# A change to a kernel

A Trainium2 kernel in Tile for eight cores. Each change is traced through the code before it is run; then its result is given, and at the end why.

## The inputs

From the reference program:

~~~python
kernel_name = 'mk_macaron_d1_jaxref_r2_a7ff87'
~~~

The reference program's inputs, by name, type and shape, before any split over the cores:

~~~text
L0_attn_x: bfloat16 [1, 4096, 1024]
L0_attn_W_in: bfloat16 [2048, 1024]
L0_attn_conv_w: bfloat16 [1024, 4]
L0_attn_conv_b: bfloat16 [1024]
L0_attn_W_xproj: bfloat16 [96, 1024]
L0_attn_W_dt: bfloat16 [1024, 64]
L0_attn_b_dt: bfloat16 [1024]
L0_attn_A_log: bfloat16 [1024, 16]
L0_attn_Dskip: bfloat16 [1024]
L0_attn_W_out: bfloat16 [1024, 1024]
L0_ffn_weight: bfloat16 [1024, 1024]
L0_ffn_bias: bfloat16 [1024]
~~~

## The kernel

This version passes the check below. Lines that stand in the diff are not repeated here, as marked.

~~~python
# ... lines 1 to 12 stand in the diff
ALU = mybir.AluOpType
AF = mybir.ActivationFunctionType
AX = mybir.AxisListType
P = 128
D = 1024
KB = D // P
NST = 16
NCH = 4
CT = 1024
GROUP = [list(range(8))]
LN_EPS = 1e-5
W_EPS = 1e-10
# ... lines 25 to 30 stand in the diff
        "L0_attn_W_dt": (ch, None),
        "L0_attn_b_dt": (ch,),
        "L0_attn_A_log": (ch, None),
        "L0_attn_Dskip": (ch,),
    }
def kernel(tc, ins, outs):
    nc = tc.nc
    ins = {k: v[tuple(slice(None) for _ in v.shape)] for k, v in ins.items()}
    outs = [o[tuple(slice(None) for _ in o.shape)] for o in outs]
    pid = nc.sync.partition_id()
# ... lines 41 to 84 stand in the diff
            if w == 1:
# ... lines 86 to 402 stand in the diff
~~~

## The check

Each version is built for the chip and then run in the instruction-level simulator with its race detector on. The run must end, and the outputs must be finite and agree with the reference within bounds. A version can fail by a data race, a semaphore race, a deadlock, NaN or inf, wrong values, a read of memory that it has not written, or a refusal by the build. The simulator fills memory that was never written with NaN and refuses most reads of bytes that still belong to an earlier tile. Tile gives a tile its slot at its first write; tiles of one tag take their slots in the order in which the code first writes them, while other ready work may be reordered; a deadlock over slots is found when the kernel is built.

## Change 1, to the kernel above

~~~diff
--- before.py
+++ after.py
@@ -1,12 +1,8 @@
+from contextlib import ExitStack
 import concourse.bass as bass
 import concourse.tile as tile
 from concourse import mybir
 from concourse.masks import make_identity
-from concourse.kernels.custom_comms.mesh import (
-    tile_mesh_allgather_device,
-    tile_mesh_reducescatter_device,
-    tile_mesh_alltoall_device,
-)
 F32 = mybir.dt.float32
 BF16 = mybir.dt.bfloat16
 F16 = mybir.dt.float16
@@ -25,6 +21,9 @@
 def input_shard_spec():
     ch = ("core_a", "core_b", "hbm")
     return {
+        "L0_attn_W_in": (None, ch),
+        "L0_attn_W_out": (None, ch),
+        "L0_ffn_weight": (None, ch),
         "L0_attn_conv_w": (ch, None),
         "L0_attn_conv_b": (ch,),
         "L0_attn_W_xproj": (None, ch),
@@ -41,44 +40,130 @@
     x_d = ins["L0_attn_x"].rearrange("a t d -> (a t) d")
     out_d = outs[0].rearrange("a t d -> (a t) d")
     bc_d = [nc.dram_tensor(f"bc_scratch{c}", [96, CT], F16) for c in range(NCH)]
-    from contextlib import ExitStack
     with ExitStack() as es:
         const = es.enter_context(tc.tile_pool(name="const", bufs=1))
         work = es.enter_context(tc.tile_pool(name="work", bufs=2))
         stage = es.enter_context(tc.tile_pool(name="stage", bufs=4))
         scanp = es.enter_context(tc.tile_pool(name="scanp", bufs=3))
-        bcp = es.enter_context(tc.tile_pool(name="bcp", bufs=4))
-        psw = es.enter_context(tc.tile_pool(name="psw", bufs=6, space=bass.MemoryType.PSUM))
+        bcp = es.enter_context(tc.tile_pool(name="bcp", bufs=2))
+        psw = es.enter_context(tc.tile_pool(name="psw", bufs=2, space=bass.MemoryType.PSUM))
         psy = es.enter_context(tc.tile_pool(name="psy", bufs=1, space=bass.MemoryType.PSUM))
-        flip = [0]
-        def evac(out, in_):
-            flip[0] ^= 1
-            if flip[0]:
-                nc.scalar.copy(out, in_)
-            else:
-                nc.vector.tensor_copy(out, in_)
-        xt = []
-        t0 = stage.tile([P, D], BF16, name="xt", bufs=4)
-        nc.sync.dma_start(t0[:], x_d[bass.ds(pid * P, P), :])
-        xt.append(t0)
-        wfs = [bcp.tile([P, 4, D], BF16, name=f"wf{i}", tag="bc") for i in range(2)]
-        w_d = ins["L0_ffn_weight"].rearrange("(b p) i -> p b i", p=P)
-        for b in range(0, KB, 2):
-            nc.sync.dma_start(wfs[b // 4][:, b % 4 : b % 4 + 2, :], w_d[:, b : b + 2, :])
+        es.enter_context(tc.manual_schedule())
+        def bank(tag, shape=(P, 512), dtp=F32):
+            return psw.tile(list(shape), dtp, name="ps_" + tag, tag=tag)
+        open_now = [0]
+        def collective(shared_outs, body, shared_ins=(), sems=1, stream=None, gap=1):
+            while open_now[0]:
+                yield
+            open_now[0] = 1
+            with tc.collective(
+                replica_groups=GROUP, shared_outs=shared_outs, shared_ins=list(shared_ins), sems=sems, stream=stream
+            ) as cc:
+                for _ in range(gap):
+                    yield
+                body(cc)
+            open_now[0] = 0
+            yield
+        def a2a(out, in_, out_sync=None):
+            def body(cc):
+                inc = cc.remote_dma_broadcast_einops(
+                    out, in_, remote_sem=cc.sems[0], rearrange="R P S F -> S P R F"
+                )
+                cc.wait_inc(cc.sems[0], inc, acquire=[out])
+            return collective([out], body)
+        def allgather(out, in_, stream=None):
+            def body(cc):
+                inc = cc.remote_dma_broadcast_einops(
+                    out, in_, remote_sem=cc.sems[0], repeat="R P F -> S P R F"
+                )
+                cc.wait_inc(cc.sems[0], inc, acquire=[out])
+            return collective([out], body, stream=stream)
+        def drain(*gens):
+            for g in gens:
+                for _ in g:
+                    pass
+        wfn = bcp.tile([P, KB, P], BF16, name="wfn", tag="cc")
+        nc.sync.dma_start(wfn[:], ins["L0_ffn_weight"].rearrange("(b p) i -> p b i", p=P))
+        xt = [stage.tile([P, D], BF16, name="xt") for _ in range(NCH)]
+        nc.sync.dma_start(xt[0][:], x_d[bass.ds(pid * P, P), :])
+        winn = bcp.tile([P, 2 * KB, P], BF16, name="winn", tag="bb")
+        w_in = ins["L0_attn_W_in"].rearrange("(b p) i -> p b i", p=P)
+        nc.sync.dma_start(winn[:, 0:KB, :], w_in[:, 0:KB, :])
+        nc.sync.dma_start(winn[:, KB:, :], w_in[:, KB:, :])
+        won = bcp.tile([P, KB, P], BF16, name="won", tag="cc")
+        nc.sync.dma_start(won[:], ins["L0_attn_W_out"].rearrange("(b p) i -> p b i", p=P))
         for c in range(1, NCH):
-            t = stage.tile([P, D], BF16, name="xt", bufs=4)
-            nc.sync.dma_start(t[:], x_d[bass.ds(pid * P + c * CT, P), :])
-            xt.append(t)
+            nc.sync.dma_start(xt[c][:], x_d[bass.ds(pid * P + c * CT, P), :])
         ident = const.tile([P, P], BF16, name="ident")
         make_identity(nc, ident[:])
-        ident16 = const.tile([P, P], F16, name="ident16")
-        nc.vector.tensor_copy(ident16[:], ident[:])
-        nident = const.tile([P, P], BF16, name="nident")
-        nc.vector.tensor_scalar_mul(nident[:], ident[:], -1.0)
         ones = const.tile([P, P], F32, name="ones")
         nc.vector.memset(ones[:], 1.0)
         mhalf = const.tile([P, 1], F32, name="mhalf")
         nc.vector.memset(mhalf[:], -0.5)
+        ident16 = const.tile([P, P], F16, name="ident16")
+        nc.vector.tensor_copy(ident16[:], ident[:])
+        acc = const.tile([P, 1], F32, name="acc")
+        nc.vector.tensor_reduce(acc[:], wfn[:], axis=AX.XY, op=ALU.add, apply_absolute_value=True)
+        accs = const.tile([P, 8, 1], F32, name="accs")
+        drain(allgather(accs[:], acc[:]))
+        def norm(halves, scale_ap, name, dtp, tag):
+            st = work.tile([P, 2, 6], F32, name="st")
+            for h in range(2):
+                nc.vector.bn_stats(st[:, h, :], halves[h])
+            mv = work.tile([P, 2], F32, name="mv")
+            nc.vector.bn_aggr(mv[:], st[:])
+            rs = work.tile([P, 1], F32, name="rs")
+            nc.vector.tensor_scalar(rs[:], mv[:, 1:2], LN_EPS, None, ALU.add)
+            nc.gpsimd.tensor_tensor(rs[:], rs[:], mhalf[:], ALU.pow)
+            yield
+            if scale_ap is not None:
+                nc.vector.tensor_scalar(rs[:], rs[:], scale_ap, None, ALU.mult)
+            xn = work.tile([P, D], dtp, name="xn", bufs=1)
+            for h in range(2):
+                nc.vector.tensor_scalar(
+                    xn[:, h * 512 : h * 512 + 512], halves[h], mv[:, 0:1], rs[:], ALU.subtract, ALU.mult
+                )
+            yield
+            pt = bank(tag, (P, KB, P), dtp)
+            idt = ident if dtp == BF16 else ident16
+            for j in range(KB):
+                nc.tensor.transpose(pt[:, j, :], xn[:, j * P : j * P + P], idt[:])
+            yield
+            xnT = work.tile([P, KB, P], dtp, name=name)
+            nc.scalar.copy(xnT[:], pt[:])
+            return xnT
+        wfT = const.tile([P, KB, D], BF16, name="wfT")
+        winu = const.tile([P, KB, D], BF16, name="winu")
+        winz = const.tile([P, KB, D], BF16, name="winz")
+        woutT = const.tile([P, KB, D], BF16, name="woutT")
+        def transpose_shard(src, tag):
+            pt = bank("pb", (P, KB, P), BF16)
+            for j in range(KB):
+                nc.tensor.transpose(pt[:, j, :], src[:, j, :], ident[:])
+            sh_t = work.tile([P, D], BF16, name="wsh", tag=tag, bufs=1)
+            nc.scalar.copy(sh_t[:], pt[:].rearrange("p b i -> p (b i)"))
+            return sh_t
+        accp = bank("pc")
+        nc.tensor.matmul(accp[:, :8], ones[:], accs[:, :, 0], start=True, stop=True)
+        tot = const.tile([P, 1], F32, name="tot")
+        nc.vector.tensor_reduce(tot[:], accp[:, :8], axis=AX.X, op=ALU.add)
+        th = const.tile([P, 1], F32, name="th")
+        nc.vector.tensor_scalar(th[:], tot[:], 1.0 / (D * D), W_EPS, ALU.mult, ALU.add)
+        nth = const.tile([P, 1], F32, name="nth")
+        nc.vector.tensor_scalar_mul(nth[:], th[:], -0.5)
+        nc.vector.tensor_scalar_mul(th[:], th[:], 0.5)
+        tern = work.tile([P, KB, P], BF16, name="tern", tag="xnT")
+        tl = work.tile([P, KB, P], BF16, name="tl", tag="x1nT")
+        nc.vector.tensor_scalar(tl[:], wfn[:], nth[:], None, ALU.is_lt)
+        for h in range(2):
+            sl = slice(h * 4, h * 4 + 4)
+            nc.vector.scalar_tensor_tensor(tern[:, sl, :], wfn[:, sl, :], th[:, 0:1], tl[:, sl, :], ALU.is_gt, ALU.subtract)
+        sh = const.tile([P, 1], F32, name="sh")
+        nc.vector.tensor_scalar_mul(sh[:], tot[:], 0.5 / (D * D))
+        wsh = transpose_shard(tern, "x2")
+        drain(allgather(wfT[:], wsh[:], stream="w"))
+        wsh = transpose_shard(winn[:, 0:KB, :], "o")
+        drain(allgather(winu[:], wsh[:], stream="w"))
         def load_col(name, key, w=1):
             raw = const.tile([P, w], BF16, name=name + "_r")
             src = ins[key]
@@ -86,317 +171,311 @@
                 src = src.unsqueeze(1)
             nc.scalar.dma_start(raw[:], src)
             f = const.tile([P, w], F32, name=name)
-            nc.vector.tensor_copy(f[:], raw[:])
-            return f
-        cw = load_col("cw", "L0_attn_conv_w", 4)
-        cb = load_col("cb", "L0_attn_conv_b")
-        bdt = load_col("bdt", "L0_attn_b_dt")
-        alog = load_col("alog", "L0_attn_A_log", NST)
-        dsk = load_col("dsk", "L0_attn_Dskip")
-        amat = const.tile([P, NST], F32, name="amat")
-        nc.scalar.activation(amat[:], alog[:], AF.Exp)
-        nc.vector.tensor_scalar_mul(amat[:], amat[:], -1.0)
-        cdiag = const.tile([P, 4, P], BF16, name="cdiag")
-        for k in range(4):
-            nc.vector.tensor_scalar_mul(cdiag[:, k, :], ident[:], cw[:, k : k + 1])
-        ddiag = const.tile([P, P], BF16, name="ddiag")
-        nc.vector.tensor_scalar_mul(ddiag[:], ident[:], dsk[:, 0:1])
+            return raw, f
+        biasr = const.tile([P, D], BF16, name="biasr")
+        nc.vector.memset(biasr[:], 0.0)
+        nc.scalar.dma_start(biasr[0:1, :], ins["L0_ffn_bias"].unsqueeze(0))
+        e0 = const.tile([P, P], BF16, name="e0")
+        nc.vector.memset(e0[:], 0.0)
+        nc.vector.memset(e0[0:1, :], 0.5)
+        cols = {}
+        for name, key, w in (
+            ("cw", "L0_attn_conv_w", 4), ("cb", "L0_attn_conv_b", 1), ("bdt", "L0_attn_b_dt", 1),
+            ("alog", "L0_attn_A_log", NST), ("dsk", "L0_attn_Dskip", 1),
+        ):
+            cols[name] = load_col(name, key, w)
         wxn = const.tile([96, P], BF16, name="wxn")
         nc.scalar.dma_start(wxn[:], ins["L0_attn_W_xproj"])
         wdn = const.tile([P, 64], BF16, name="wdn")
         nc.scalar.dma_start(wdn[:], ins["L0_attn_W_dt"])
-        biasr = const.tile([P, D], BF16, name="biasr")
-        nc.gpsimd.memset(biasr[:], 0.0)
-        nc.scalar.dma_start(biasr[0:1, :], ins["L0_ffn_bias"].unsqueeze(0))
-        e0 = const.tile([P, P], BF16, name="e0")
-        nc.vector.memset(e0[:], 0.0)
-        nc.vector.memset(e0[0:1, :], 0.5)
-        acc = const.tile([P, KB], F32, name="acc")
-        for b in range(KB):
-            if b % 2 == 0:
-                junk = work.tile([P, D], BF16, name="junk", tag="o", bufs=1)
-                nc.scalar.activation(junk[:], wfs[b // 4][:, b % 4, :], AF.Abs, accum_out=acc[:, b : b + 1])
-            else:
-                nc.vector.tensor_reduce(
-                    acc[:, b : b + 1], wfs[b // 4][:, b % 4, :], axis=AX.X, op=ALU.add, apply_absolute_value=True
-                )
-        accp = psw.tile([P, 512], F32, name="pw")
-        nc.tensor.matmul(accp[:, :KB], ones[:], acc[:], start=True, stop=True)
-        tot = const.tile([P, 1], F32, name="tot")
-        nc.vector.tensor_reduce(tot[:], accp[:, :KB], axis=AX.X, op=ALU.add)
-        sh = const.tile([P, 1], F32, name="sh")
-        nc.vector.tensor_scalar_mul(sh[:], tot[:], 0.5 / (D * D))
-        th = const.tile([P, 1], F32, name="th")
-        nc.vector.tensor_scalar(th[:], tot[:], 1.0 / (D * D), W_EPS, ALU.mult, ALU.add)
-        nc.vector.tensor_scalar_mul(th[:], th[:], 0.5)
-        nth = const.tile([P, 1], F32, name="nth")
-        nc.vector.tensor_scalar_mul(nth[:], th[:], -1.0)
-        wfT = const.tile([P, KB, D], BF16, name="wfT")
-        for b in range(KB):
-            g = work.tile([P, D], BF16, name="tg", tag="xnT")
-            nc.vector.tensor_scalar(g[:], wfs[b // 4][:, b % 4, :], th[:], None, ALU.is_gt)
-            l = work.tile([P, D], BF16, name="tl", tag="x1nT")
-            nc.vector.tensor_scalar(l[:], wfs[b // 4][:, b % 4, :], nth[:], None, ALU.is_lt)
-            for h in range(2):
-                pt = psw.tile([P, 4, P], F32, name="pw")
-                for j in range(4):
-                    ib = h * 4 + j
-                    nc.tensor.matmul(pt[:, j, :], g[:, ib * P : ib * P + P], ident[:], start=True, stop=False)
-                    nc.tensor.matmul(pt[:, j, :], l[:, ib * P : ib * P + P], nident[:], start=False, stop=True)
-                evac(wfT[:, h * 4 : h * 4 + 4, b * P : b * P + P], pt[:])
-        winT = const.tile([P, KB, 2 * D], BF16, name="winT")
-        woutT = const.tile([P, KB, D], BF16, name="woutT")
-        def load_wT(dst, src, b0, nb):
-            for bq in range(b0, b0 + nb, 4):
-                nat = bcp.tile([P, 4, D], BF16, name="nat", tag="bc")
-                nc.sync.dma_start(
-                    nat[:], src[bq * P : bq * P + 4 * P, :].rearrange("(b p) i -> p b i", p=P)
-                )
-                for i in range(4):
-                    b = bq + i
-                    pt = psw.tile([P, KB, P], BF16, name="pw")
-                    for j in range(KB):
-                        nc.tensor.transpose(pt[:, j, :], nat[:, i, j * P : j * P + P], ident[:])
-                    evac(dst[:, :, b * P : b * P + P], pt[:])
-        def small_w():
-            pt = psw.tile([P, P], BF16, name="pw")
+        wxT = const.tile([P, 96], BF16, name="wxT")
+        wdT = const.tile([96, P], BF16, name="wdT")
+        amat = const.tile([P, NST], F32, name="amat")
+        cdiag = const.tile([P, 4, P], BF16, name="cdiag")
+        ddiag = const.tile([P, P], BF16, name="ddiag")
+        cw, cb, bdt, alog, dsk = (cols[k][1] for k in ("cw", "cb", "bdt", "alog", "dsk"))
+        def small_consts():
+            for raw, f in cols.values():
+                nc.vector.tensor_copy(f[:], raw[:])
+            nc.scalar.activation(amat[:], alog[:], AF.Exp)
+            nc.vector.tensor_scalar_mul(amat[:], amat[:], -1.0)
+            for k in range(4):
+                nc.vector.tensor_scalar_mul(cdiag[:, k, :], ident[:], cw[:, k : k + 1])
+            nc.vector.tensor_scalar_mul(ddiag[:], ident[:], dsk[:, 0:1])
+            pt = bank("pb", (P, P), BF16)
             nc.tensor.transpose(pt[:, :96], wxn[:], ident[:96, :96])
-            wxT = const.tile([P, 96], BF16, name="wxT")
             nc.scalar.copy(wxT[:], pt[:, :96])
-            pt2 = psw.tile([P, P], BF16, name="pw")
+            pt2 = bank("pb", (P, P), BF16)
             nc.tensor.transpose(pt2[:64, :], wdn[:], ident[:])
-            wdT = const.tile([96, P], BF16, name="wdT")
             nc.vector.memset(wdT[:], 0.0)
             nc.scalar.copy(wdT[:64, :], pt2[:64, :])
-            return wxT, wdT
-        def norm(halves, scale_ap, name, dtp):
-            st = work.tile([P, 2, 6], F32, name="st")
-            for h in range(2):
-                nc.vector.bn_stats(st[:, h, :], halves[h])
-            mv = work.tile([P, 2], F32, name="mv")
-            nc.vector.bn_aggr(mv[:], st[:])
-            rs = work.tile([P, 1], F32, name="rs")
-            nc.vector.tensor_scalar(rs[:], mv[:, 1:2], LN_EPS, None, ALU.add)
-            nc.gpsimd.tensor_tensor(rs[:], rs[:], mhalf[:], ALU.pow)
-            if scale_ap is not None:
-                nc.vector.tensor_scalar(rs[:], rs[:], scale_ap, None, ALU.mult)
-            xn = work.tile([P, D], dtp, name="xn", bufs=1)
-            for h in range(2):
-                nc.vector.tensor_scalar(
-                    xn[:, h * 512 : h * 512 + 512], halves[h], mv[:, 0:1], rs[:], ALU.subtract, ALU.mult
-                )
-            pt = psw.tile([P, KB, P], dtp, name="pw")
-            idt = ident if dtp == BF16 else ident16
-            for j in range(KB):
-                nc.tensor.transpose(pt[:, j, :], xn[:, j * P : j * P + P], idt[:])
-            xnT = work.tile([P, KB, P], dtp, name=name)
-            nc.scalar.copy(xnT[:], pt[:])
-            return xnT
         def halves_of(t):
             return [t[:, 0:512], t[:, 512:1024]]
-        def ffn(src, xnT, dst, after=None):
-            pss = []
-            for h in range(2):
-                sl = slice(h * 512, h * 512 + 512)
-                ps = psw.tile([P, 512], F32, name="pw")
-                nc.tensor.matmul(ps[:], e0[:], biasr[:, sl], start=True, stop=False)
-                nc.tensor.matmul(ps[:], ident[:], src[:, sl], start=False, stop=False)
+        def ffn_half(src, xnT, h, tag):
+            sl = slice(h * 512, h * 512 + 512)
+            ps = bank(tag)
+            nc.tensor.matmul(ps[:], e0[:], biasr[:, sl], start=True, stop=False)
+            nc.tensor.matmul(ps[:], ident[:], src[:, sl], start=False, stop=False)
+            for k in range(KB):
+                nc.tensor.matmul(ps[:], xnT[:, k, :], wfT[:, k, sl], start=False, stop=(k == KB - 1))
+            return ps
+        x1nTs, ubufs, zTs, ucs, dts, dtus, yps = {}, {}, {}, {}, {}, {}, {}
+        def proj_half(w, x1nT, h, tag):
+            ps = bank(tag, (P, 4, P))
+            for j in range(4):
+                ob = h * 4 + j
                 for k in range(KB):
-                    nc.tensor.matmul(ps[:], xnT[:, k, :], wfT[:, k, sl], start=False, stop=(k == KB - 1))
-                nc.scalar.copy(dst[:, sl], ps[:])
-                pss.append(ps[:])
-                if after is not None:
-                    after(h)
-            return pss
-        x1s, x1nTs, ubufs, zTs, ucs, dts, dtus = {}, {}, {}, {}, {}, {}, {}
+                    nc.tensor.matmul(
+                        ps[:, j, :], w[:, k, ob * P : ob * P + P], x1nT[:, k, :], start=(k == 0), stop=(k == KB - 1)
+                    )
+            return ps
         def stage_a(c):
-            xnT = norm(halves_of(xt[c]), sh[:, 0:1], "xnT", BF16)
-            x1 = stage.tile([P, D], BF16, name="x1")
-            pss = ffn(xt[c], xnT, x1)
-            x1s[c] = x1
-            x1nT = norm(pss, None, "x1nT", F16)
+            x1 = xt[c]
+            xnT = yield from norm(halves_of(x1), sh[:, 0:1], "xnT", BF16, "pa")
+            yield
+            pss = [ffn_half(x1, xnT, 0, "pa")]
+            yield
+            pss.append(ffn_half(x1, xnT, 1, "pa"))
+            nc.scalar.copy(x1[:, 0:512], pss[0][:])
+            yield
+            nc.scalar.copy(x1[:, 512:1024], pss[1][:])
+            x1nT = yield from norm([p[:] for p in pss], None, "x1nT", F16, "pa")
             x1nTs[c] = x1nT
             yield
             uT = work.tile([P, KB, P], F16, name="uT", bufs=1)
-            for h in range(2):
-                ps = psw.tile([P, 4, P], F32, name="pw")
-                for j in range(4):
-                    ob = h * 4 + j
-                    for k in range(KB):
-                        nc.tensor.matmul(
-                            ps[:, j, :], winT[:, k, ob * P : ob * P + P], x1nT[:, k, :],
-                            start=(k == 0), stop=(k == KB - 1),
-                        )
-                nc.scalar.copy(uT[:, h * 4 : h * 4 + 4, :], ps[:])
-                yield
+            p0 = proj_half(winu, x1nT, 0, "pa")
+            yield
+            p1 = proj_half(winu, x1nT, 1, "pa")
+            nc.scalar.copy(uT[:, 0:4, :], p0[:])
+            yield
+            nc.scalar.copy(uT[:, 4:8, :], p1[:])
             ub = work.tile([P, 16 + CT], F16, name="ub")
             ubufs[c] = ub
-            tile_mesh_alltoall_device(
-                tc, ub[:, 16:].rearrange("p (r f) -> p r f", r=8), uT[:], replica_groups=GROUP
-            )
-            yield
-        def stage_b(c):
+            yield from a2a(ub[:, 16:].rearrange("p (r f) -> p r f", r=8), uT[:])
+        zps = {}
+        def stage_z(c, fin=True):
+            zps[c] = [proj_half(winz, x1nTs[c], 0, "pc")]
+            yield
+            zps[c].append(proj_half(winz, x1nTs[c], 1, "pc"))
+            yield
+            if fin:
+                silu_z(c)
+                yield
+        def silu_z(c):
+            zT = stage.tile([P, KB, P], F16, name="zT", bufs=3)
+            zTs[c] = zT
+            for h in range(2):
+                nc.scalar.activation(zT[:, h * 4 : h * 4 + 4, :], zps[c][h][:], AF.Silu)
+        def stage_b(c, with_z=True):
             ub = ubufs[c]
             if c == 0:
-                nc.gpsimd.memset(ub[:, 0:16], 0.0)
+                nc.vector.memset(ub[:, 0:16], 0.0)
             else:
                 nc.vector.tensor_copy(ub[:, 0:16], ubufs[c - 1][:, CT : CT + 16])
-            uc = work.tile([P, CT], F16, name="uc")
-            ucs[c] = uc
-            for h in range(2):
-                ps = psw.tile([P, 512], F32, name="pw")
+            pcv = []
+            for h in range(2):
+                ps = bank("pb")
                 for k in range(4):
                     o = 13 + k + h * 512
                     nc.tensor.matmul(ps[:], cdiag[:, k, :], ub[:, o : o + 512], start=(k == 0), stop=(k == 3))
-                nc.scalar.activation(uc[:, h * 512 : h * 512 + 512], ps[:], AF.Silu, bias=cb[:, 0:1])
-            pr = work.tile([96, CT], F16, name="pr", bufs=1)
-            for h in range(2):
-                ps = psw.tile([P, 512], F32, name="pw")
+                pcv.append(ps)
+            if with_z:
+                yield from stage_z(c, False)
+            else:
+                yield
+            uc = work.tile([P, CT], F16, name="uc")
+            ucs[c] = uc
+            for h in range(2):
+                nc.scalar.activation(uc[:, h * 512 : h * 512 + 512], pcv[h][:], AF.Silu, bias=cb[:, 0:1])
+            if with_z:
+                silu_z(c)
+            yield
+            pxs = []
+            for h in range(2):
+                ps = bank("pb")
                 nc.tensor.matmul(ps[:96, :], wxT[:], uc[:, h * 512 : h * 512 + 512], start=True, stop=True)
-                nc.scalar.copy(pr[:, h * 512 : h * 512 + 512], ps[:96, :])
+                pxs.append(ps)
+            yield
+            pr = work.tile([96, CT], F16, name="pr", tag="prx", bufs=1)
+            for h in range(2):
+                nc.scalar.copy(pr[:, h * 512 : h * 512 + 512], pxs[h][:96, :])
             shd = work.tile([12, CT], F16, name="shd", bufs=1)
-            tile_mesh_reducescatter_device(tc, shd[:], pr[:], "R (S p) f -> S p f", replica_groups=GROUP)
-            xd = work.tile([96, CT], F16, name="xd", bufs=1)
+            def rs_body(cc):
+                inc = cc.remote_dma_broadcast_einops(
+                    shd[:], pr[:], remote_sem=cc.sems[0], reduce="R (S p) f -> S p f", op=ALU.add
+                )
+                cc.wait_inc(cc.sems[0], inc, acquire=[shd[:]], acquire_for_writing=[pr[:]])
+            yield from collective([shd[:]], rs_body, shared_ins=[pr[:]])
+            xd = work.tile([96, CT], F16, name="xd", tag="prx", bufs=1)
             bcd = bc_d[c][:, :]
-            with tc.collective(replica_groups=GROUP, shared_outs=[xd[:], bcd], sems=2) as cc:
+            def ag_body(cc):
                 s0, s1 = cc.sems
                 i0 = cc.remote_dma_broadcast_einops(xd[:], shd[:], remote_sem=s0, repeat="R p f -> S (R p) f")
                 i1 = cc.remote_dma_broadcast_einops(bcd, shd[:], remote_sem=s1, repeat="R p f -> S (R p) f")
                 cc.wait_inc(s0, i0, acquire=[xd[:]])
                 cc.wait_inc(s1, i1, acquire=[bcd])
-            yield
-            x1nT = x1nTs[c]
-            zT = stage.tile([P, KB, P], F16, name="zT", bufs=3)
-            zTs[c] = zT
-            for h in range(2):
-                ps = psw.tile([P, 4, P], F32, name="pw")
-                for j in range(4):
-                    ob = KB + h * 4 + j
-                    for k in range(KB):
-                        nc.tensor.matmul(
-                            ps[:, j, :], winT[:, k, ob * P : ob * P + P], x1nT[:, k, :],
-                            start=(k == 0), stop=(k == KB - 1),
-                        )
-                nc.scalar.activation(zT[:, h * 4 : h * 4 + 4, :], ps[:], AF.Silu)
-                yield
+            yield from collective([xd[:], bcd], ag_body, sems=2)
+            yield
             dt = work.tile([P, CT], F32, name="dt")
             dts[c] = dt
-            for h in range(2):
-                sl = slice(h * 512, h * 512 + 512)
-                ps = psw.tile([P, 512], F32, name="pw")
-                nc.tensor.matmul(ps[:], wdT[:], xd[:, sl], start=True, stop=True)
-                nc.scalar.activation(dt[:, sl], ps[:], AF.Softplus, bias=bdt[:, 0:1])
+            pds = []
+            for h in range(2):
+                ps = bank("pb")
+                nc.tensor.matmul(ps[:], wdT[:], xd[:, h * 512 : h * 512 + 512], start=True, stop=True)
+                pds.append(ps)
+            yield
+            for h in range(2):
+                nc.scalar.activation(dt[:, h * 512 : h * 512 + 512], pds[h][:], AF.Softplus, bias=bdt[:, 0:1])
+            yield
             dtu = work.tile([P, CT], BF16, name="dtu")
             nc.vector.tensor_tensor(dtu[:], uc[:], dt[:], ALU.mult)
             dtus[c] = dtu
             yield
-        hstate = {}
-        yps = {}
-        def stage_s(c):
-            dt, dtu, uc = dts[c], dtus[c], ucs[c]
-            py = psy.tile([P, CT], F32, name="py")
-            yps[c] = py
-            hs = work.tile([P, NST], F32, name="hs")
-            hstate[c] = hs
-            for h in range(2):
-                nc.tensor.matmul(py[:, h * 512 : h * 512 + 512], ddiag[:], uc[:, h * 512 : h * 512 + 512], start=True, stop=False)
-            bbs, ccs, das, bs = {}, {}, {}, {}
-            def pre(n):
-                if n >= NST:
-                    return
-                if n % 4 == 0:
-                    bb = bcp.tile([P, 4, CT], F16, name="bb", tag="bc")
-                    nc.sync.dma_start(bb[:], bc_d[c][64 + n : 68 + n, :].partition_broadcast(P))
-                    cc = bcp.tile([P, 4, CT], F16, name="cc", tag="bc")
-                    nc.sync.dma_start(cc[:], bc_d[c][80 + n : 84 + n, :].partition_broadcast(P))
-                    bbs[n // 4], ccs[n // 4] = bb, cc
-                da = scanp.tile([P, CT], F32, name="da")
-                nc.scalar.activation(da[:], dt[:], AF.Exp, scale=amat[:, n : n + 1])
-                das[n] = da
-                b = scanp.tile([P, CT], BF16, name="b", bufs=4)
-                eng = nc.gpsimd if n % 8 in (2, 4, 7) else nc.vector
-                eng.tensor_tensor(b[:], dtu[:], bbs[n // 4][:, n % 4, :], ALU.mult)
-                bs[n] = b
-            pre(0)
-            pre(1)
-            for n in range(NST):
-                pre(n + 2)
-                hh = scanp.tile([P, CT], BF16, name="hh")
-                init = 0.0 if c == 0 else hstate[c - 1][:, n : n + 1]
-                nc.vector.tensor_tensor_scan(hh[:], das[n][:], bs[n][:], init, ALU.mult, ALU.add)
-                if c < NCH - 1:
-                    nc.gpsimd.tensor_copy(hs[:, n : n + 1], hh[:, CT - 1 : CT])
-                hc = scanp.tile([P, CT], BF16, name="hc")
-                nc.gpsimd.tensor_tensor(hc[:], hh[:], ccs[n // 4][:, n % 4, :], ALU.mult)
-                for h in range(2):
-                    sl = slice(h * 512, h * 512 + 512)
-                    nc.tensor.matmul(py[:, sl], ident[:], hc[:, sl], start=False, stop=(n == NST - 1))
-                yield
         def stage_c(c):
             py = yps[c]
             yT = work.tile([P, CT], BF16, name="yT", tag="yT", bufs=1)
             for h in range(2):
                 nc.scalar.copy(yT[:, h * 512 : h * 512 + 512], py[:, h * 512 : h * 512 + 512])
             yr = work.tile([P, 8, P], BF16, name="yr", tag="yr", bufs=1)
-            tile_mesh_alltoall_device(
-                tc, yr[:], yT[:].rearrange("p (s f) -> p s f", s=8), replica_groups=GROUP
-            )
-            yield
-            yg = work.tile([P, 8, P], BF16, name="yg", tag="yg", bufs=1)
+            yield from a2a(yr[:], yT[:].rearrange("p (s f) -> p s f", s=8))
+            yg = yr
             nc.vector.tensor_tensor(yg[:], yr[:], zTs[c][:], ALU.mult)
+            yield
             x2 = work.tile([P, D], BF16, name="x2", tag="x2", bufs=1)
+            pss = []
             for h in range(2):
                 sl = slice(h * 512, h * 512 + 512)
-                ps = psw.tile([P, 512], F32, name="pw")
-                nc.tensor.matmul(ps[:], ident[:], x1s[c][:, sl], start=True, stop=False)
+                ps = bank("pc")
+                nc.tensor.matmul(ps[:], ident[:], xt[c][:, sl], start=True, stop=False)
                 for k in range(KB):
                     nc.tensor.matmul(ps[:], yg[:, k, :], woutT[:, k, sl], start=False, stop=(k == KB - 1))
-                nc.scalar.copy(x2[:, sl], ps[:])
-            yield
-            xnT = norm(halves_of(x2), sh[:, 0:1], "xnT", BF16)
+                pss.append(ps)
+                if h == 1:
+                    nc.scalar.copy(x2[:, 0:512], pss[0][:])
+                yield
+            nc.scalar.copy(x2[:, 512:1024], pss[1][:])
+            xnT = yield from norm(halves_of(x2), sh[:, 0:1], "xnT", BF16, "pc")
             yield
             o = work.tile([P, D], BF16, name="o", tag="o", bufs=1)
-            def send(h):
+            p0 = ffn_half(x2, xnT, 0, "pc")
+            yield
+            p1 = ffn_half(x2, xnT, 1, "pc")
+            nc.scalar.copy(o[:, 0:512], p0[:])
+            yield
+            nc.scalar.copy(o[:, 512:1024], p1[:])
+            for h in range(2):
                 sl = slice(h * 512, h * 512 + 512)
-                og = bcp.tile([P, 8, 512], BF16, name="og", tag="bc")
-                tile_mesh_allgather_device(tc, og[:], o[:, sl], "R P F -> S P R F", replica_groups=GROUP)
+                og = work.tile([P, 8, 512], BF16, name="og", bufs=1)
+                yield from allgather(og[:], o[:, sl])
                 nc.sync.dma_start(
                     out_d[c * CT : c * CT + CT, sl].rearrange("(r p) f -> p r f", p=P), og[:]
                 )
-            ffn(x2, xnT, o, send)
-            yield
-        def drain(*gens):
+        bbs, ccs, das, bs, hcs, hstate = {}, {}, {}, {}, {}, {}
+        NG = NCH * NST
+        def load_bb(q):
+            if q >= NG // 4:
+                return
+            c, n = q // 4, q % 4 * 4
+            bb = bcp.tile([P, 4, CT], F16, name="bb", tag="bb")
+            nc.sync.dma_start(bb[:], bc_d[c][64 + n : 68 + n, :].partition_broadcast(P))
+            bbs[q] = bb
+        def load_cc(q):
+            if q >= NG // 4:
+                return
+            c, n = q // 4, q % 4 * 4
+            cc = bcp.tile([P, 4, CT], F16, name="cc", tag="cc")
+            nc.sync.dma_start(cc[:], bc_d[c][80 + n : 84 + n, :].partition_broadcast(P))
+            ccs[q] = cc
+        def pre(g):
+            if g >= NG:
+                return
+            c, n = g // NST, g % NST
+            da = scanp.tile([P, CT], F32, name="da", bufs=4)
+            nc.scalar.activation(da[:], dts[c][:], AF.Exp, scale=amat[:, n : n + 1])
+            das[g] = da
+            b = scanp.tile([P, CT], BF16, name="b", bufs=4)
+            eng = nc.gpsimd if n % 8 in (2, 4, 7) else nc.vector
+            eng.tensor_tensor(b[:], dtus[c][:], bbs[g // 4][:, n % 4, :], ALU.mult)
+            bs[g] = b
+        def scan(g):
+            c, n = g // NST, g % NST
+            if n == 0:
+                hstate[c] = work.tile([P, NST], F32, name="hs")
+            hh = scanp.tile([P, CT], BF16, name="hh")
+            init = 0.0 if c == 0 else hstate[c - 1][:, n : n + 1]
+            nc.vector.tensor_tensor_scan(hh[:], das.pop(g)[:], bs.pop(g)[:], init, ALU.mult, ALU.add)
+            hc = scanp.tile([P, CT], BF16, name="hc", bufs=4)
+            nc.gpsimd.tensor_tensor(hc[:], hh[:], ccs[g // 4][:, n % 4, :], ALU.mult)
+            if c < NCH - 1:
+                nc.gpsimd.tensor_copy(hstate[c][:, n : n + 1], hh[:, CT - 1 : CT])
+            hcs[g] = hc
+        def ysum(g):
+            c, n = g // NST, g % NST
+            if n == 0:
+                py = psy.tile([P, CT], F32, name="py")
+                yps[c] = py
+                for h in range(2):
+                    sl = slice(h * 512, h * 512 + 512)
+                    nc.tensor.matmul(py[:, sl], ddiag[:], ucs[c][:, sl], start=True, stop=False)
+            hc = hcs.pop(g)
+            for h in range(2):
+                sl = slice(h * 512, h * 512 + 512)
+                nc.tensor.matmul(yps[c][:, sl], ident[:], hc[:, sl], start=False, stop=(n == NST - 1))
+        def seq(*gens):
             for g in gens:
-                for _ in g:
-                    pass
-        def interleave(main, sides):
-            sides = list(sides)
-            i = 0
-            for _ in main:
-                while sides:
-                    g = sides[i % len(sides)]
-                    if next(g, StopIteration) is StopIteration:
-                        sides.remove(g)
-                        continue
-                    i += 1
-                    break
-            drain(*sides)
-        ga = {c: stage_a(c) for c in range(NCH)}
-        gb = {c: stage_b(c) for c in range(NCH)}
-        gc = {c: stage_c(c) for c in range(NCH)}
-        load_wT(winT, ins["L0_attn_W_in"], 0, KB)
-        wxT, wdT = small_w()
-        drain(ga[0])
-        load_wT(winT, ins["L0_attn_W_in"], KB, KB)
-        drain(gb[0])
-        load_wT(woutT, ins["L0_attn_W_out"], 0, KB)
-        drain(ga[1])
-        for c in range(NCH):
-            if c + 1 < NCH:
-                drain(gb[c + 1])
-            if c >= 1:
-                drain(gc[c - 1])
-            if c + 2 < NCH:
-                drain(ga[c + 2])
-            drain(stage_s(c))
-        drain(gc[NCH - 1])
+                yield from g
+        def step(gens):
+            for g in list(gens):
+                if next(g, StopIteration) is StopIteration:
+                    gens.remove(g)
+        small_consts()
+        drain(stage_a(0))
+        b0 = stage_b(0, with_z=False)
+        a1 = stage_a(1)
+        for _ in range(4):
+            next(b0)
+        live = [b0, a1]
+        rest = []
+        def weights_late():
+            w1 = transpose_shard(winn[:, KB:, :], "yT")
+            w2 = transpose_shard(won, "yr")
+            yield
+            yield from allgather(winz[:], w1[:], stream="w")
+            yield from allgather(woutT[:], w2[:], stream="w")
+        while b0 in live:
+            step(live)
+        load_bb(0)
+        load_cc(0)
+        pre(0)
+        pre(1)
+        sides = live
+        wl = weights_late()
+        for g in range(NG + 2):
+            c, n = g // NST, g % NST
+            if n % 4 == 2 and g < NG:
+                load_bb(g // 4 + 1)
+            if n % 4 == 0 and g < NG:
+                load_cc(g // 4 + 1)
+            pre(g + 2)
+            if g < NG:
+                scan(g)
+            if g >= 2:
+                ysum(g - 2)
+            if c == 0:
+                if n == 0:
+                    sides = [seq(a1, stage_a(2)), wl]
+                if n == 5:
+                    sides.insert(0, seq(stage_z(0), stage_b(1)))
+                if n < 6:
+                    step(sides)
+            elif c < NCH and n == 0:
+                if c + 1 < NCH:
+                    sides.insert(0, stage_b(c + 1))
+                if c + 2 < NCH:
+                    sides.append(stage_a(c + 2))
+            if n == 1 and c >= 1:
+                sides.append(stage_c(c - 1))
+            step(sides)
+            if c < NCH and n == 13:
+                drain(*[s for s in sides[:1]]) if c + 1 < NCH else None
+        drain(*sides)
~~~

### Trace

1. Hunks in order.
 - Imports: the mesh helpers go and `ExitStack` moves up.
 - `input_shard_spec`: `W_in`, `W_out` and `ffn_weight` become column shards of 128.
 - Pools: `bcp` has bufs 2 (tags `bb`, `cc`), `psw` has bufs 2 (tags `pa`, `pb`, `pc`), and `manual_schedule` is entered.
 - New generators `collective`, `a2a` and `allgather`, gated by `open_now`.
 - Weights: shards are transposed and gathered into `wfT`, `winu`, `winz`, `woutT`; the |w| sum goes through `accs`.
 - Stages a, b, z, c become finer generators; `xt` is overwritten as x1; `pr` and `xd` share tag `prx`; `og` moves to `work`.
 - Scan: split into `load_bb`, `load_cc`, `pre`, `scan`, `ysum` over g = 0..65, with a new driver loop.

2. Space. PSUM: three `psw` tags times 2 banks is 6; `py` is [128,1024] F32, 4 KiB, 2 banks. That makes 8 of 8.
 SBUF bytes per partition, small tiles rounded to 32:
 - const: four weights 65536, the rest 6080, so 71616.
 - work: 256 for `st`/`mv`/`rs`, `xn` 2048, `xnT` 4096, `x1nT` 4096, `x2`/`o`/`yT`/`yr` 8192, `uT` 2048, `ub` 4160, `uc` 4096, `prx` 2048, `shd` 2048, `dt` 8192, `dtu` 4096, `hs` 128, `og` 8192, so 53696.
 - stage: 8192 + 6144 = 14336.
 - scanp: 16384 + 8192 + 6144 + 8192 = 38912.
 - bcp: 2·8192·2 = 32768.
 The total is 211328. The Trainium skill's SBUF page gives about 208 KiB usable. It fits by about 1,500 bytes.

3. Weights. `wfn[p,b,i]` is w[128b+p, i]; its transposes give `sh_t[i, o]`, and the gather puts core R's rows in `wfT[:, R, :]`, the layout that `ffn_half` indexes with k. `winu` and `winz` take blocks 0–7 and 8–15. `accs` is summed across partitions by `ones` and across ranks by the reduce. `nth` is taken before `th` is halved, so it is -0.5 times the full value, as required. `tern` is (w > th) − (w < nth). The arithmetic closes.

4. Can `while open_now[0]: yield` trap a drain? A collective takes two resumptions: open, then body. `next(b0)` four times leaves b0 holding its reduce; the `while b0 in live` loop takes eight steps, and a1 reaches its eighth segment (second `xn`) without a collective.
 g=0 runs a1 segments 9 and 10 and `wl` 1 and 2 (winz open). g=1: a1 11 and 12, `wl` body, woutT open. g=2: a1 waits, `wl` body, a1 opens. g=3: a1 body, then `stage_a(2)` segment 1. No trap so far.

5. Middle of chunk 0. At g=5 `seq(stage_z(0), stage_b(1))` is inserted and two steps run: both z halves. g=6: silu. g=7: `stage_b(1)` conv plus z half 0. g=8: z half 1. g=9: uc and silu_z. g=10: wx matmuls. g=11: `pr` copies and the reduce opens. g=12: reduce body, in `step(sides)` at the end of the trip. g=13: the gather of `[xd[:], bcd]` opens.
 `if c < NCH and n == 13` then drains this same generator, which itself holds the collective, so it finishes. The `ag_body` for chunk 1 is therefore traced at g=13. `stage_a(2)` waits at its a2a and opens at g=14, which is harmless.
 Slots: `x1nT2` (g=10) follows the last read of `x1nT0` (g=5). `ub2` follows the tail copy from `ub0` (g=7). Both close.

6. Who writes `bc_d[c]` before `load_bb` and `load_cc` read it?
 `load_bb(g // 4 + 1)` runs at n%4 == 2. The first one for chunk 1 is q=4 at g=14, after the drain at g=13. That closes.
 `load_cc(g // 4 + 1)` runs at n%4 == 0. At g=12 it is `load_cc(4)`: c = 4 // 4 = 1, n = 0, so it issues `nc.sync.dma_start(cc[:], bc_d[c][80 + n : 84 + n, :].partition_broadcast(P))` on `bc_d[1][80:84]`.

7. Recount of step 6. Before the load at g=12, the seq has had 2 resumptions at g=5 and one at each of g=6..11: eight in all. They are z1, z2, silu, b.1, b.2, b.3, b.4 and b.5, the reduce's open. `shd` of chunk 1 has not been produced, and the only writer of `bc_d[1]`, `cc.remote_dma_broadcast_einops(bcd, shd[:], ...)`, comes at g=13.
 Could a dependency hold the load back for that writer? The writer is later in code order, so the pair is a read followed by a write: the write waits for the read, never the reverse. Rows 80–83 are read while no one has written them. `bc_d[1]` is a separate DRAM tensor, so no value from chunk 0 stands there either.
 `ccs[4]` is then used by `scan(16)` to `scan(19)` in `hc = hh * cc`, then summed into `py` and stage_c(1). The fault reaches the output and is met on every schedule.

8. Later chunks. `stage_b(2)` starts at g=16, one segment a trip: reduce opened at g=20, gather opened at g=22, body at g=23. `load_cc(8)` is at g=28, so it closes there. Only the crossing from chunk 0 to chunk 1 is early, because `stage_b(1)` starts at n=7, after `stage_z(0)`.

9. Slot order. `load_cc(1)` at g=0 is written before `wl` has transposed `won`. Tag `cc` has two slots: `cc0` takes the one of `wfn`, and `cc1` needs the one of `won`. Is that a cycle? The transposes of `won` on TensorE need only `ident` and a `pb` bank, nothing behind the SP load, so they can run ahead of it.
 Likewise at g=23 both `stage_a(3)` segment 8 and `stage_c(0)` segment 7 write `xn`, which has bufs=1. The second write waits for the transposes of `stage_a(3)` at g=24. TensorE has only `ysum(22)` in front of those, whose `hc` comes from an earlier scan. No instruction cycle appears.
 If `manual_schedule` gave slots strictly in global code order, both places would stop the build. The printed lines do not show that, so it remains a possible deadlock.

10. Scan slots in steady state. `cc(q+1)` at g=4q follows the last use of `cc(q-1)` at g=4q−1. `bb(q+1)` at g=4q+2 follows `pre(4q-1)` at g=4q−3. `da` and `b` have 4 slots with at most 3 live; `py1` at g=18 follows the copies out of `py0` at g=17. `pr` and `xd` share a slot in code order, with `acquire_for_writing=[pr[:]]` between them. These close.

11. Ranking. The certain fault is `load_cc(4)` at g=12 reading `bc_d[1]` before chunk 1's gather at g=13: a read of never-written DRAM, which the simulator holds as NaN, so the symptom could also be named NaN on the way. A build stop over `won` or `xn` is possible only under a stricter scheduler. The forecast is a failure by a read of memory not yet written.

Verdict before the run: it reads memory that it has not written, or goes out of bounds (chance of passing: 7 in 100).

### Result

The version produced NaN or inf.

~~~text
concourse.bass_interp.WorkerFailure: Worker process crashed during simulation: 4 (exit code 1), 5 (exit code 1), 6 (exit code 1), 7 (exit code 1), 8 (exit code 1)
Worker 4 raised bass_rust.NonfiniteError: bc_scratch1 has 524288 nan elements, 100%
(The other workers' errors are in this exception's `raised`, and on stderr.)
~~~

## Trying a fix

Steps 6 and 7 found it. The four rows that `load_cc(4)` reads at g=12, broadcast to 128 partitions, are 4 · 1024 · 128 = 524288 elements of `bc_scratch1`, the message's count and its 100%. The printed message names worker 4's error only.

~~~diff
--- before.py
+++ after.py
@@ -455,5 +455,5 @@
             if n % 4 == 2 and g < NG:
                 load_bb(g // 4 + 1)
-            if n % 4 == 0 and g < NG:
+            if n % 4 == 2 and g < NG:
                 load_cc(g // 4 + 1)
             pre(g + 2)
~~~

`load_cc(4)` moves to g=14, behind the gather drained at g=13 and before `scan(16)`. The other crossings load at g=30 and g=46, after gathers at g=23 and g=39. Slots still close: `cc(q+1)` comes at 4q+2, the last use of `cc(q-1)` at 4q-1. No buffer is added, and `load_cc(1)` now follows the transposes of `won`. The main risk is a race in later chunks that the early crash hid; a pass is more likely. Chance of passing: 77 in 100.

The patched version passed the check.

The run confirms that `load_cc(4)` at g=14, behind the gather drained at g=13, cures the fault, and no race or slot fault showed in later chunks; the patched version was not run on a chip. It gives up two trips of lead: `cc` is now issued two trips before its first `scan` instead of four, in the same trip as `bb`. The rest of the prefetch across chunks stays, and no other place needs mending.

## Why change 1 failed

`cc.wait_inc(s1, i1, acquire=[bcd])` only declares that a count will come, and of this core's accesses to `bcd` only the later ones wait for it. Before the change `pre` loaded `cc` inside `stage_s(c)`, which the driver ran after `gb[c]` was drained.

On a chip (not run) the harm is real: the DMA would fetch whatever stale bytes the scratch held, and `ccs[4]` would multiply them into `hc` for g=16 to 19 and so into the output.

The trace in hindsight. Steps 6 and 7 decided it. Recounted, their eight resumptions before the load hold, the last being the reduce's open; so do the 211328 bytes of step 2, with about 1,500 spare, and, in step 8, the g=28 read of chunk 2 after its g=23 gather. Only the verdict's label differs: the run reports the unwritten read as NaN, the name that step 11 had allowed for.

Step 9's doubt about a build stop is settled: the failing version was built and simulated, so neither `won` nor `xn` stopped the build. The patched version moves `load_cc(1)` to g=2, after the transposes of `won` at g=0, and keeps the two `xn` writes at g=23. Step 9 had rested on how `manual_schedule` hands out slots, which the printed lines do not show.

To carry over. When a change prefetches across iterations while generators produce the data, count the resumptions at the first chunk crossing for each load separately: a read traced before its writer gets no wait from that writer's `acquire=`.
